# A change to a kernel

A Trainium2 kernel in Tile for eight cores. Each change is traced through the code before it is run; then its result is given, and at the end why.

## The inputs

From the reference program:

~~~python
kernel_name = 'mk_xattn_ffn_d1_seqx_r8_f5a9f1'
~~~

The reference program's inputs, by name, type and shape, before any split over the cores:

~~~text
x: bfloat16 [16, 256, 128]
ctx_1024: bfloat16 [16, 64, 128]
L0_xattn_Wk: bfloat16 [128, 128]
L0_xattn_Wv: bfloat16 [128, 128]
L0_xattn_bv: bfloat16 [128]
L0_xattn_Wq: bfloat16 [128, 128]
L0_xattn_bq: bfloat16 [128]
L0_xattn_Wo: bfloat16 [128, 128]
L0_xattn_bo: bfloat16 [128]
L0_ffn_Wr: bfloat16 [128, 8]
L0_ffn_br: bfloat16 [8]
L0_ffn_W1: bfloat16 [8, 128, 512]
L0_ffn_b1: bfloat16 [8, 512]
L0_ffn_g1: bfloat16 [8, 512]
L0_ffn_be1: bfloat16 [8, 512]
L0_ffn_W2: bfloat16 [8, 512, 128]
L0_ffn_b2: bfloat16 [8, 128]
L0_ffn_g2: bfloat16 [8, 128]
L0_ffn_be2: bfloat16 [8, 128]
~~~

## The kernel

This version passes the check below.

~~~python
import ml_dtypes
import numpy as np
from concourse import mybir
from concourse.libnrt import (
    PhysicalAddress,
    get_dma_mask_from_physical,
    logical_to_physical_core_id,
)
BF = mybir.dt.bfloat16
F16 = mybir.dt.float16
F32 = mybir.dt.float32
U32 = mybir.dt.uint32
AF = mybir.ActivationFunctionType
ALU = mybir.AluOpType
AX = mybir.AxisListType
ET = mybir.EngineType
EPS = 1e-5
CHIP = ("core_a", "core_b", "hbm")
def input_shard_spec():
    return {"x": (CHIP, None, None), "ctx_1024": (CHIP, None, None)}
def _route(arm, src_rank, dst_rank):
    base = arm.logical - arm.logical % 8
    s = logical_to_physical_core_id(base + src_rank, arm.node_id_4, trn_type="TRN2")
    d = logical_to_physical_core_id(base + dst_rank, arm.node_id_4, trn_type="TRN2")
    return PhysicalAddress.from_phys(d, node_id=arm.node_id_4), get_dma_mask_from_physical(s, d)
def kernel(tc, ins, outs):
    nc = tc.nc
    pe, act, dve, pool, sp = nc.tensor, nc.scalar, nc.vector, nc.gpsimd, nc.sync
    W = {k: ins["L0_ffn_" + k] for k in ("Wr", "br", "W1", "b1", "g1", "be1", "W2", "b2", "g2", "be2")}
    A = {k: ins["L0_xattn_" + k] for k in ("Wk", "Wv", "bv", "Wq", "bq", "Wo", "bo")}
    blob = np.zeros((128, 128 * 3 + 12 + 512), np.float32)
    eye = np.eye(128, dtype=np.float32)
    blob[:, 0:128] = eye
    blob[:, 128:256] = eye
    blob[127, 128:256] = -1.0
    blob[:, 255] = 0.0
    blob[0, 256 + 127] = 1.0
    for j in range(4):
        blob[j, 384 + j] = 1.0
        blob[j, 388 + j] = -1.0
        blob[4 + j, 388 + j] = 1.0
        blob[j, 396 + 128 * j:524 + 128 * j] = 1.0
    cdram = nc.inline_tensor(blob.astype(ml_dtypes.bfloat16), name="consts_bf")
    sb_cm = tc.sbuf_pool(name="sb", bufs=1)
    wk_cm = tc.sbuf_pool(name="wk", bufs=2)
    ps_cm = tc.psum_pool(name="ps", bufs=1)
    with sb_cm as sb, wk_cm as wk, ps_cm as ps:
        def T(shape, dt, name):
            return sb.tile(shape, dt, name=name)
        def PS(tag, shape, dt, name):
            return ps.tile(shape, dt, name=name, tag=tag, bufs={"z": 3, "h": 2, "a": 1, "s": 1, "m": 1}[tag])
        C = T([128, 908], BF, "C")
        IB = C[:, 0:128]
        X = T([128, 2, 2, 128], BF, "X")
        CTX = T([128, 128], BF, "CTX")
        WK, WQ, WV, WO = (T([128, 128], BF, n) for n in ("WK", "WQ", "WV", "WO"))
        W1 = T([128, 8, 512], BF, "W1")
        W2 = T([128, 8, 4, 128], BF, "W2")
        W1p = T([128, 8, 512], BF, "W1p")
        W2p = T([128, 8, 4, 128], BF, "W2p")
        GBR = T([16, 512], BF, "GBR")
        BQ = T([128, 2], BF, "BQ")
        BO = T([1, 128], BF, "BO")
        BR = T([1, 8], BF, "BR")
        WR = T([128, 8], BF, "WR")
        G2R = T([8, 128], BF, "G2R")
        FR = T([12, 2, 128], BF, "FR")
        B2R = T([8, 2, 128], BF, "B2R")
        ones = T([128, 128], BF, "ones")
        dve.memset(ones[:], 1.0)
        junk = T([128, 512], BF, "junk")
        dve.memset(junk[:], 0.0)
        IH = T([128, 128], F16, "IH")
        sp.dma_start(out=X[:], in_=ins["x"][:, :, :].rearrange("b (p a) d -> p b a d", a=2))
        act.dma_start(out=WQ[:], in_=A["Wq"][:, :])
        sp.dma_start(out=C[:, 0:396], in_=cdram[:, 0:396])
        act.dma_start(out=WK[:], in_=A["Wk"][:, :])
        act.preload_act_table_set("natural_log_exp_and_others")
        sp.dma_start(out=BQ[:, 0:1], in_=A["bq"][:].rearrange("(p o) -> p o", o=1))
        sp.dma_start(out=CTX[:], in_=ins["ctx_1024"][:, :, :].rearrange("b c d -> (b c) d"))
        sp.dma_start(out=WO[:], in_=A["Wo"][:, :])
        sp.dma_start(out=WV[:], in_=A["Wv"][:, :])
        pool.dma_start(out=BO[:], in_=A["bo"][:].rearrange("(o p) -> o p", o=1))
        pool.dma_start(out=BQ[:, 1:2], in_=A["bv"][:].rearrange("(p o) -> p o", o=1))
        pool.dma_start(out=GBR[0:8, :], in_=W["g1"][:, :])
        pool.dma_start(out=GBR[8:16, :], in_=W["be1"][:, :])
        pool.dma_start(out=W1p[127:128, :, :], in_=W["b1"][:, :].rearrange("(o e) f -> o e f", o=1))
        for e in range(0, 8, 2):
            sp.dma_start(out=W1[:, e:e + 2, :], in_=W["W1"][e:e + 2, :, :].rearrange("e d f -> d e f"))
            if e == 2:
                sp.dma_start(out=W2[:, 0:2], in_=W["W2"][0:2, :, :].rearrange("e (f c) d -> f e c d", c=4))
        for e in range(2, 8, 2):
            sp.dma_start(out=W2[:, e:e + 2], in_=W["W2"][e:e + 2, :, :].rearrange("e (f c) d -> f e c d", c=4))
        pool.dma_start(out=WR[:], in_=W["Wr"][:, :])
        pool.dma_start(out=BR[:], in_=W["br"][:].rearrange("(o p) -> o p", o=1))
        pool.memset(B2R[:], 0.0)
        pool.dma_start(out=C[0:12, 396:908], in_=cdram[0:12, 396:908])
        pool.memset(FR[:], 0.0)
        pool.dma_start(out=B2R[4:8], in_=W["b2"][:, :].rearrange("(g j) d -> j g d", g=2))
        pool.dma_start(out=G2R[:], in_=W["g2"][:, :])
        pool.dma_start(out=FR[4:8], in_=W["g2"][:, :].rearrange("(g j) d -> j g d", g=2))
        pool.dma_start(out=FR[8:12], in_=W["be2"][:, :].rearrange("(g j) d -> j g d", g=2))
        iota = T([128, 8], F32, "iota")
        pool.iota(iota[:], pattern=[[1, 8]], base=0, channel_multiplier=0, allow_small_or_imprecise_dtypes=True)
        eps1 = T([128, 1], F32, "eps1")
        dve.memset(eps1[:], EPS)
        xaT = T([128, 2, 256], F16, "xaT")
        dve.memset(xaT[:], 1.0)
        xnT = T([128, 4, 128], F16, "xnT")
        dve.memset(xnT[:], 1.0)
        VO = T([128, 2, 2, 128], F16, "VO")
        dve.memset(VO[:], 0.0)
        O512 = T([128, 32], BF, "O512")
        dve.memset(O512[:], 1.0 / 512)
        O128 = T([128, 32], BF, "O128")
        dve.memset(O128[:], 1.0 / 128)
        ONEH = T([1, 128], F16, "ONEH")
        dve.memset(ONEH[:], 1.0)
        jp = PS("z", [128, 512], F32, "jp")
        def warm(n, w=512):
            for _ in range(n):
                pe.matmul(jp[:, 0:w], lhsT=junk[:, 0:128], rhs=junk[:, 0:w], start=True, stop=True)
        XA = T([128, 4, 128], F16, "XA")
        XN = T([128, 4, 128], F16, "XN")
        st1 = T([128, 4, 6], F32, "st1")
        mv1 = T([128, 4, 2], F32, "mv1")
        lv1 = T([128, 4], F32, "lv1")
        rs1 = T([128, 4], F32, "rs1")
        P = T([128, 2, 2, 64], F16, "P")
        psm = T([128, 4], F32, "psm")
        nmx = T([128, 4], F32, "nmx")
        rinv = T([128, 4], F32, "rinv")
        PT = T([128, 2, 128], F16, "PT")
        X2 = T([128, 4, 128], F32, "X2")
        st2 = T([128, 4, 6], F32, "st2")
        mv2 = T([128, 4, 2], F32, "mv2")
        lv2s = T([128, 4], F32, "lv2s")
        rs2 = T([128, 4], F32, "rs2")
        def bn(b, src, st):
            for a in range(2):
                dve.bn_stats(st[:, 2 * b + a, :], src(2 * b + a))
        def ag(b, st, mv):
            for i in (2 * b, 2 * b + 1):
                dve.bn_aggr(mv[:, i, :], st[:, i, :])
        def rstd(b, mv, lv, rs):
            r = slice(2 * b, 2 * b + 2)
            act.activation(lv[:, r], mv[:, r, 1], AF.Ln, bias=eps1[:, 0:1])
            act.activation(rs[:, r], lv[:, r], AF.Exp, scale=-0.5)
        def norm(b, out, src, mv, rs):
            for i in (2 * b, 2 * b + 1):
                dve.tensor_scalar(out[:, i, :], src(i), mv[:, i, 0:1], rs[:, i:i + 1], op0=ALU.subtract, op1=ALU.mult)
        def turn(b, src, dst):
            tp = PS("h", [128, 2, 128], F16, "tp")
            for a in range(2):
                pe.transpose(tp[:, a, :], src[:, 2 * b + a, :], IH[:])
            return lambda: act.copy(dst, tp[0:127, :, :])
        xs = lambda i: X[:, i // 2, i % 2, :]
        x2s = lambda i: X2[:, i, :]
        W1P = {}
        def prep_w1(e, tag="z"):
            w1_p = PS(tag, [128, 512], F32, "w1_p")
            pe.matmul(w1_p[:], lhsT=C[:, 128:256], rhs=W1[:, e, :], start=True, stop=True)
            return lambda: act.copy(W1p[0:127, e, :], w1_p[0:127, :])
        GB = T([128, 8, 4, 2], BF, "GB")
        def prep_gb():
            gb_p = PS("m", [128, 4, 16], BF, "gb_p")
            for c in range(4):
                pe.transpose(gb_p[:, c, :], GBR[:, c::4], IB[0:16, 0:16])
            dve.tensor_copy(GB[:].rearrange("p e c s -> p c s e"), gb_p[:].rearrange("p c (s e) -> p c s e", s=2))
        def prep_w2(e):
            pool.tensor_tensor(W2p[:, e], W2[:, e], GB[:, e, :, 0:1].broadcast_to([128, 4, 128]), op=ALU.mult)
        CDB = T([8, 2, 4, 128], BF, "CDB")
        MK = T([8, 4], F32, "MK")
        CDP, CDRP = {}, {}
        def rows_a(g):
            CDP[g] = PS("a", [128, 4, 2], F32, "cd_p")
            for j in range(4):
                for c in range(4):
                    pe.matmul(CDP[g][:, j, :], lhsT=W2[:, 4 * g + j, c, :], rhs=GB[:, 4 * g + j, c, :], start=c == 0, stop=c == 3)
        def rows_b(g):
            CDc = T([128, 2, 4], BF, f"CDc{g}")
            dve.tensor_copy(CDc[:].rearrange("p s j -> p j s"), CDP[g][:])
            CDP[g] = CDc
        def rows_c(g):
            CDRP[g] = PS("a", [8, 128], BF, "cdr_p")
            pe.transpose(CDRP[g][:], CDP[g][:].rearrange("p s j -> p (s j)"), IB)
        def rows_d(g):
            CDR = T([8, 1, 128], BF, f"CDR{g}")
            dve.tensor_tensor(CDR[:, 0, :], CDRP[g][:], B2R[:, g, :], op=ALU.add)
            for j in range(4):
                act.activation(CDB[:, g, j, :], CDR[:, 0, :], AF.Copy, scale=MK[:, j:j + 1])
        G2T = T([128, 8], F32, "G2T")
        DG = T([128, 8, 128], BF, "DG")
        def prep_g2t():
            g2_p = PS("a", [128, 8], BF, "g2_p")
            pe.transpose(g2_p[:], G2R[:], IB[0:8, 0:8])
            dve.tensor_copy(G2T[:], g2_p[:])
        def prep_dg(e):
            act.activation(DG[:, e, :], IB, AF.Copy, scale=G2T[:, e:e + 1])
        WRp = T([128, 8], F16, "WRp")
        def prep_wr():
            wr_p = PS("m", [128, 8], F32, "wr_p")
            pe.matmul(wr_p[:], lhsT=C[:, 128:256], rhs=WR[:], start=True, stop=False)
            pe.matmul(wr_p[:], lhsT=C[0:1, 256:384], rhs=BR[0:1, :], start=False, stop=True)
            dve.tensor_copy(WRp[:], wr_p[:])
        LG = T([128, 4, 8], F32, "LG")
        mx8 = T([128, 4, 8], F32, "mx8")
        ix8 = T([128, 4, 8], U32, "ix8")
        ixf = T([128, 4, 2], F32, "ixf")
        dl = T([128, 4], F32, "dl")
        ex = T([128, 4], F32, "ex")
        gk = T([128, 4, 2], F32, "gk")
        exq = T([128, 4], F32, "exq")
        geq = T([128, 4, 2, 8], F32, "geq")
        gate = T([128, 4, 8], F32, "gate")
        CM = T([128, 2, 2, 2, 12], BF, "CM")
        gte = T([128, 4, 2, 8], F32, "gte")
        def router(part):
            if part == 0:
                lg_p = PS("m", [128, 4, 8], F32, "lg_p")
                for i in range(4):
                    pe.matmul(lg_p[:, i, :], lhsT=xnT[:, i, :], rhs=WRp[:], start=True, stop=True)
                dve.tensor_copy(LG[:], lg_p[:])
            elif part == 1:
                for i in range(4):
                    dve.max(mx8[:, i, :], LG[:, i, :])
                for i in range(4):
                    dve.max_index(ix8[:, i, :], mx8[:, i, :], LG[:, i, :])
                dve.tensor_tensor(dl[:], mx8[:, :, 1], mx8[:, :, 0], op=ALU.subtract)
                dve.tensor_copy(ixf[:], ix8[:, :, 0:2])
                act.activation(ex[:], dl[:], AF.Exp)
            elif part == 2:
                dve.tensor_tensor(geq[:], iota[:].rearrange("p (a k e) -> p a k e", a=1, k=1).broadcast_to([128, 4, 2, 8]), ixf[:].rearrange("p a (k e) -> p a k e", e=1).broadcast_to([128, 4, 2, 8]), op=ALU.is_equal)
                dve.tensor_scalar(exq[:], ex[:], 1.0, None, op0=ALU.add)
            elif part == 3:
                dve.reciprocal(gk[:, :, 0], exq[:])
            elif part == 4:
                dve.tensor_tensor(gk[:, :, 1], gk[:, :, 0], ex[:], op=ALU.mult)
            elif part == 5:
                dve.tensor_tensor(gte[:], geq[:], gk[:].rearrange("p a (k e) -> p a k e", e=1).broadcast_to([128, 4, 2, 8]), op=ALU.mult)
            elif part == 6:
                dve.tensor_tensor(gate[:], gte[:, :, 0, :], gte[:, :, 1, :], op=ALU.add)
            else:
                for g in range(2):
                    dve.tensor_copy(CM[:, :, g, :, 8:12], gate[:, :, 4 * g:4 * g + 4].rearrange("p (b a) e -> p b a e", b=2))
        OUT = T([128, 2, 2, 128], BF, "OUT")
        RCV = T([128, 7, 2, 256], BF, "RCV")
        H, HQ, Z, ST, ACC, WW, WWQ, VEE, R1, R2, S2, MSB, PR, GC = ({} for _ in range(14))
        def mm1(i, hc):
            b, e = i // 8, i % 8
            xr = xnT[:, 2 * b:2 * b + 2, :].rearrange("p a t -> p (a t)")
            if hc == 0:
                H[i] = wk.tile([128, 4, 256], BF, name="H", bufs=4)
                HQ[i] = wk.tile([128, 4, 256], BF, name="HQ", bufs=4)
            hp = PS("h", [128, 2, 256], F32, "hp")
            for k in range(2):
                pe.matmul(hp[:, k, :], lhsT=W1p[:, e, 2 * hc + k::4], rhs=xr, start=True, stop=True)
            act.activation(H[i][:, 2 * hc:2 * hc + 2, :], hp[:], AF.Relu)
        def sq(i, hc):
            hs = slice(2 * hc, 2 * hc + 2)
            eng = pool if hc == 0 and i >= 7 and i < 15 else dve
            eng.tensor_tensor(HQ[i][:, hs, :], H[i][:, hs, :], H[i][:, hs, :], op=ALU.mult)
        def mm2(i):
            g, j, e = i // 4, i % 4, i % 8
            if j % 2 == 0:
                Z[g, j // 2] = PS("z", [128, 2, 256], F32, "zt")
            z = Z[g, j // 2]
            for c in range(4):
                pe.matmul(z[:, j % 2, :], lhsT=W2p[:, e, c, :], rhs=H[i][:, c, :], start=c == 0 and j % 2 == 0, stop=False)
        def stat(i):
            g, j = i // 4, i % 4
            if j == 0:
                ST[g] = PS("s", [128, 2, 2, 4, 32], F32, "st")
            for s, src in ((0, H[i]), (1, HQ[i])):
                for t in range(2):
                    for c in ((0, 1, 2, 3) if s == 0 else (2, 3, 0, 1)):
                        pe.matmul(ST[g][:, t, s, j, :], lhsT=src[:, c, 128 * t:128 * t + 128], rhs=O512[:], start=c == (0, 2)[s], stop=c == (3, 1)[s])
        def s1a(g):
            st = ST[g][:, :, :, :, 0]
            MSB[g] = wk.tile([128, 2, 8], BF, name="MSb")
            msq = wk.tile([128, 2, 4], F32, name="msq")
            ve = wk.tile([128, 2, 4], F32, name="ve")
            lv = wk.tile([128, 2, 4], F32, name="lv")
            VEE[g] = wk.tile([128, 2, 4], F32, name="vee")
            m = wk.tile([128, 2, 4], F32, name="m")
            dve.tensor_copy(m[:], st[:, :, 0, :])
            dve.tensor_tensor(msq[:], m[:], m[:], op=ALU.mult)
            dve.scalar_tensor_tensor(ve[:], st[:, :, 1, :], EPS, msq[:], op0=ALU.add, op1=ALU.subtract)
            dve.tensor_scalar(ve[:], ve[:], EPS, None, op0=ALU.max)
            act.activation(lv[:], ve[:], AF.Ln)
            act.activation(MSB[g][:, :, 4:8], lv[:], AF.Exp, scale=0.5)
            dve.tensor_copy(MSB[g][:, :, 0:4], m[:])
            dve.tensor_scalar(VEE[g][:], ve[:], EPS, None, op0=ALU.mult)
        def s1b(g):
            r1_p = PS("m", [8, 2, 128], BF, "r1_p")
            for t in range(2):
                pe.transpose(r1_p[:, t, :], MSB[g][:, t, :], IB)
            R1[g] = wk.tile([8, 256], BF, name="R1")
            dve.tensor_copy(R1[g][:], r1_p[:].rearrange("p t d -> p (t d)"))
        def s2a(g, k):
            if k == 0:
                WW[g] = wk.tile([128, 4, 256], BF, name="WW")
                WWQ[g] = wk.tile([128, 4, 256], BF, name="WWQ")
            for j in (2 * k, 2 * k + 1):
                pe.matmul(Z[g, k][:, j % 2, :], lhsT=CDB[:, g % 2, j, :], rhs=R1[g][:], start=False, stop=j % 2 == 1)
            ks = slice(2 * k, 2 * k + 2)
            act.activation(WW[g][:, ks, :], Z[g, k][:], AF.Relu)
            dve.tensor_tensor(WWQ[g][:, ks, :], WW[g][:, ks, :], WW[g][:, ks, :], op=ALU.mult)
        def s2b(g):
            S2[g] = PS("m", [128, 2, 2, 4, 32], F32, "s2")
            for j in range(4):
                for s, src in ((0, WW[g]), (1, WWQ[g])):
                    for t in range(2):
                        pe.matmul(S2[g][:, t, s, j, :], lhsT=src[:, j, 128 * t:128 * t + 128], rhs=O128[:], start=True, stop=True)
        LV2, MU2 = {}, {}
        def s2c(g):
            s2 = S2[g][:, :, :, :, 0]
            msq2 = wk.tile([128, 2, 4], F32, name="msq2")
            v2 = wk.tile([128, 2, 4], F32, name="v2")
            LV2[g] = wk.tile([128, 2, 4], F32, name="lv2")
            MU2[g] = wk.tile([128, 2, 4], F32, name="mu2")
            dve.tensor_copy(MU2[g][:], s2[:, :, 0, :])
            dve.tensor_tensor(msq2[:], MU2[g][:], MU2[g][:], op=ALU.mult)
            dve.tensor_tensor(v2[:], s2[:, :, 1, :], msq2[:], op=ALU.subtract)
            dve.scalar_tensor_tensor(v2[:], v2[:], 0.0, VEE[g][:], op0=ALU.max, op1=ALU.add)
            act.activation(LV2[g][:], v2[:], AF.Ln)
            act.activation(LV2[g][:], LV2[g][:], AF.Exp, scale=-0.5)
        def s2d(g):
            b, gg = g // 2, g % 2
            cm = CM[:, b, gg]
            gsl = gate[:, 2 * b:2 * b + 2, 4 * gg:4 * gg + 4]
            dve.tensor_tensor(cm[:, :, 0:4], LV2[g][:], gsl, op=ALU.mult)
            dve.scalar_tensor_tensor(cm[:, :, 4:8], cm[:, :, 0:4], -1.0, MU2[g][:], op0=ALU.mult, op1=ALU.mult)
        def s2e(g):
            r2_p = PS("m", [12, 2, 128], BF, "r2_p")
            for t in range(2):
                pe.transpose(r2_p[:, t, :], CM[:, g // 2, g % 2, t, :], IB)
            R2[g] = wk.tile([12, 256], BF, name="R2")
            dve.tensor_copy(R2[g][:], r2_p[:].rearrange("p t d -> p (t d)"))
        def s3a(g, k, tag="m"):
            if k == 0:
                PR[g] = wk.tile([128, 4, 256], BF, name="PR")
            gc = PS(tag, [128, 2, 256], F32, "gc")
            for kk in range(2):
                pe.matmul(gc[:, kk, :], lhsT=C[0:12, 396 + 128 * (2 * k + kk):524 + 128 * (2 * k + kk)], rhs=R2[g][:], start=True, stop=True)
            ks = slice(2 * k, 2 * k + 2)
            dve.tensor_tensor(PR[g][:, ks, :], gc[:], WW[g][:, ks, :], op=ALU.mult)
        def s3b(g, k):
            gg, b = g % 2, g // 2
            if k == 0:
                if gg == 0:
                    ACC[b] = PS("a", [128, 2, 128], F32, "acc")
                for t in range(2):
                    pe.matmul(ACC[b][:, t, :], lhsT=R2[g][:, 128 * t:128 * t + 128], rhs=FR[:, gg, :], start=gg == 0 and t == 0, stop=False)
            for t in range(2):
                for j in (2 * k, 2 * k + 1):
                    pe.matmul(ACC[b][:, t, :], lhsT=PR[g][:, j, 128 * t:128 * t + 128], rhs=DG[:, 4 * gg + j, :], start=False, stop=gg == 1 and j == 3 and t == 1)
            if gg == 1 and k == 1:
                dve.tensor_tensor(OUT[:, b], ACC[b][:], X2[:, 2 * b:2 * b + 2, :], op=ALU.add)
        def nmax(b, t_p):
            dve.tensor_reduce(nmx[:, 2 * b:2 * b + 2], t_p[:], axis=AX.X, op=ALU.max, negate=True)
        def expo(b, t_p):
            for a in range(2):
                i = 2 * b + a
                act.activation(P[:, b, a, :], t_p[:, a, :], AF.Exp, bias=nmx[:, i:i + 1], accum_out=psm[:, i:i + 1])
        def scores(b, tag):
            t_p = PS(tag, [128, 2, 64], F32, "t_p")
            for a in range(2):
                pe.matmul(t_p[:, a, :], lhsT=xaT[:, b, 128 * a:128 * a + 128], rhs=MQ[:, 64 * b:64 * b + 64], start=True, stop=True)
            return t_p
        def ptrans(b):
            pt_p = PS("h", [128, 128], F16, "pt_p")
            pe.transpose(pt_p[:], P[:, b].rearrange("p a k -> p (a k)"), IH[:])
            dve.tensor_copy(PT[:, b, :], pt_p[:])
            dve.reciprocal(rinv[:, 2 * b:2 * b + 2], psm[:, 2 * b:2 * b + 2])
        def attend(b):
            o_p = PS("s", [128, 2, 128], F32, "o_p")
            pe.matmul(o_p[:], lhsT=PT[:, b, :], rhs=VO[:, b], start=True, stop=True)
            for a in range(2):
                i = 2 * b + a
                dve.scalar_tensor_tensor(X2[:, i, :], o_p[:, a, :], rinv[:, i:i + 1], X[:, b, a, :], op0=ALU.mult, op1=ALU.add)
        with tc.manual_schedule(engines={ET.PE, ET.Activation, ET.DVE, ET.Pool}):
            warm(6)
            bn(0, xs, st1)
            ag(0, st1, mv1)
            rstd(0, mv1, lv1, rs1)
            WQC = T([128, 128], F16, "WQC")
            dve.tensor_tensor(WQC[:, 0:127], WQ[:, 0:127], WQ[:, 127:128].broadcast_to([128, 127]), op=ALU.subtract)
            dve.tensor_copy(WQC[:, 127:128], BQ[:, 0:1])
            dve.tensor_copy(IH[:], IB)
            dve.tensor_copy(MK[:], C[0:8, 388:392])
            dve.bn_stats(st1[:, 2, :], X[:, 1, 0, :])
            norm(0, XA, xs, mv1, rs1)
            gt_p = PS("m", [128, 128], F32, "gt_p")
            pe.matmul(gt_p[:], lhsT=WK[:], rhs=WQC[:], start=True, stop=True)
            cT_p = PS("a", [128, 128], BF, "cT_p")
            pe.transpose(cT_p[:], CTX[:], IB)
            wo_p = PS("s", [128, 128], BF, "wo_p")
            pe.transpose(wo_p[:], WO[:], IB)
            GT = T([128, 128], F16, "GT")
            act.mul(GT[:], gt_p[:], float(1.0 / np.sqrt(128.0)))
            cdup = T([128, 2, 2, 64], BF, "cdup")
            act.copy(cdup[:], cT_p[:].rearrange("p (b o k) -> p b o k", b=2, o=1).broadcast_to([128, 2, 2, 64]))
            woT = T([128, 128], BF, "woT")
            act.copy(woT[:], wo_p[:])
            m_p = PS("m", [128, 128], F32, "m_p")
            pe.matmul(m_p[:], lhsT=GT[:], rhs=cdup[:, :, 0, :], start=True, stop=True)
            x0 = turn(0, XA, xaT[0:127, 0, :].rearrange("p (a t) -> p a t", a=2))
            dve.bn_stats(st1[:, 3, :], X[:, 1, 1, :])
            MQ = T([128, 128], F16, "MQ")
            dve.tensor_copy(MQ[:], m_p[:])
            ag(1, st1, mv1)
            x0()
            rstd(1, mv1, lv1, rs1)
            t0 = scores(0, "s")
            nmax(0, t0)
            hv_p = PS("m", [128, 128], F32, "hv_p")
            pe.matmul(hv_p[:], lhsT=WV[:], rhs=woT[:], start=True, stop=True)
            HV = T([128, 128], F16, "HV")
            act.copy(HV[:], hv_p[:])
            vo_p = PS("a", [128, 2, 128], F32, "vo_p")
            for b in range(2):
                pe.matmul(vo_p[:, b, :], lhsT=BQ[:, 1:2].broadcast_to([128, 128]), rhs=woT[:], start=True, stop=False)
                pe.matmul(vo_p[:, b, :], lhsT=ones[0:1, :], rhs=BO[0:1, :], start=False, stop=False)
                pe.matmul(vo_p[:, b, :], lhsT=cdup[:, b].rearrange("p a k -> p (a k)"), rhs=HV[:], start=False, stop=True)
            expo(0, t0)
            for a in range(2):
                act.copy(VO[64 * a:64 * a + 64, :, a, :], vo_p[64 * a:64 * a + 64, :, :])
            norm(1, XA, xs, mv1, rs1)
            ptrans(0)
            x1 = turn(1, XA, xaT[0:127, 1, :].rearrange("p (a t) -> p a t", a=2))
            w0 = prep_w1(0)
            w0()
            attend(0)
            x1()
            w1 = prep_w1(1)
            w1()
            bn(0, x2s, st2)
            ag(0, st2, mv2)
            rstd(0, mv2, lv2s, rs2)
            t1 = scores(1, "m")
            nmax(1, t1)
            expo(1, t1)
            norm(0, XN, x2s, mv2, rs2)
            w2 = prep_w1(2)
            warm(2)
            prep_gb()
            n0 = turn(0, XN, xnT[0:127, 0:2, :])
            n0()
            w2()
            prep_w2(0)
            prep_w2(1)
            for i in range(17):
                q, r = i // 4, i % 4
                if q >= 1 and r == 1:
                    s1a(q - 1)
                if i < 16:
                    mm1(i, 0)
                    sq(i, 0)
                if i < 16:
                    mm1(i, 1)
                if i == 1:
                    ptrans(1)
                if i < 5:
                    prep_w1(3 + i, "a")()
                if i == 2:
                    bn(1, x2s, st2)
                    ag(1, st2, mv2)
                    rstd(1, mv2, lv2s, rs2)
                    prep_wr()
                if i == 3:
                    n1 = turn(1, XN, xnT[0:127, 2:4, :])
                    n1()
                if 2 <= i < 8:
                    prep_w2(i)
                if i == 3:
                    prep_g2t()
                if 4 <= i < 8:
                    prep_dg(2 * i - 8)
                    prep_dg(2 * i - 7)
                if i == 4:
                    router(0)
                if i == 5:
                    router(1)
                if i in (4, 6):
                    rows_c(i // 2 - 2)
                    rows_d(i // 2 - 2)
                if q >= 1 and r == 2:
                    s2a(q - 1, 0)
                if q >= 1 and r == 3:
                    s2b(q - 1)
                    s2c(q - 1)
                if i == 6:
                    router(2)
                    router(3)
                if i < 16:
                    sq(i, 1)
                if i == 1:
                    attend(1)
                if i == 2:
                    norm(1, XN, x2s, mv2, rs2)
                if i == 6:
                    for part in (4, 5, 6, 7):
                        router(part)
                if q >= 1 and r == 2:
                    s2a(q - 1, 1)
                if q >= 2 and r == 0:
                    s2e(q - 2)
                if i >= 1:
                    mm2(i - 1)
                if q >= 2 and r == 0:
                    s3a(q - 2, 0)
                if i >= 1:
                    stat(i - 1)
                if q >= 2 and r == 0:
                    s3a(q - 2, 1)
                    s3b(q - 2, 0)
                if q >= 2 and r == 1:
                    s3b(q - 2, 1)
                if i in (3, 5):
                    rows_a(i // 2 - 1)
                    rows_b(i // 2 - 1)
                if q >= 1 and r == 1:
                    s1b(q - 1)
                if q >= 1 and r == 3:
                    s2d(q - 1)
            s1a(3)
            s3b(2, 1)
            s1b(3)
            s2a(3, 0)
            s2a(3, 1)
            s2b(3)
            s2c(3)
            s2d(3)
            s2e(3)
            s3a(3, 0)
            s3a(3, 1, "h")
            s3b(3, 0)
            s3b(3, 1)
        o = outs[0][:, :, :].rearrange("(r b) (p a) d -> p r b (a d)", b=2, a=2)
        n_in = None
        with tc.collective(replica_groups=[list(range(8))], shared_outs=[RCV[:]], sems=1) as cc:
            (recv,) = cc.sems
            for arm in tc.SwitchCoreId([ET.Pool, ET.SP], n=256):
                rank = arm.logical % 8
                if rank:
                    pa, mask = _route(arm, rank, 0)
                    cc.remote_dma(RCV[:, rank - 1], OUT[:].rearrange("p b a d -> p b (a d)"), remote_sem=recv, pid=pa.pnc, routing_id=pa.rid, dma_engine_mask=mask)
                else:
                    total = sum(_route(arm, r, 0)[1].bit_count() for r in range(1, 8))
                    cc.wait_entry_barrier(synchronizes=[RCV[:]])
                    cc.wait_inc(recv, total, acquire=[RCV[:]])
                    sp.dma_start(out=o[:, 0], in_=OUT[:].rearrange("p b a d -> p b (a d)"))
                    sp.dma_start(out=o[:, 1:8], in_=RCV[:])
~~~

## The check

Each version is built for the chip and then run in the instruction-level simulator with its race detector on. The run must end, and the outputs must be finite and agree with the reference within bounds. A version can fail by a data race, a semaphore race, a deadlock, NaN or inf, wrong values, a read of memory that it has not written, or a refusal by the build. The simulator fills memory that was never written with NaN and refuses most reads of bytes that still belong to an earlier tile. Tile gives a tile its slot at its first write; tiles of one tag take their slots in the order in which the code first writes them, while other ready work may be reordered; a deadlock over slots is found when the kernel is built.

## Change 1, to the kernel above

~~~diff
--- before.py
+++ after.py
@@ -76,10 +76,10 @@
         sp.dma_start(out=C[:, 0:396], in_=cdram[:, 0:396])
         act.dma_start(out=WK[:], in_=A["Wk"][:, :])
         act.preload_act_table_set("natural_log_exp_and_others")
-        sp.dma_start(out=BQ[:, 0:1], in_=A["bq"][:].rearrange("(p o) -> p o", o=1))
         sp.dma_start(out=CTX[:], in_=ins["ctx_1024"][:, :, :].rearrange("b c d -> (b c) d"))
         sp.dma_start(out=WO[:], in_=A["Wo"][:, :])
         sp.dma_start(out=WV[:], in_=A["Wv"][:, :])
+        pool.dma_start(out=BQ[:, 0:1], in_=A["bq"][:].rearrange("(p o) -> p o", o=1))
         pool.dma_start(out=BO[:], in_=A["bo"][:].rearrange("(o p) -> o p", o=1))
         pool.dma_start(out=BQ[:, 1:2], in_=A["bv"][:].rearrange("(p o) -> p o", o=1))
         pool.dma_start(out=GBR[0:8, :], in_=W["g1"][:, :])
@@ -173,22 +173,24 @@
         MK = T([8, 4], F32, "MK")
         CDP, CDRP = {}, {}
         def rows_a(g):
-            CDP[g] = PS("a", [128, 4, 2], F32, "cd_p")
+            if g == 0:
+                CDP[0] = PS("a", [128, 2, 4, 2], F32, "cd_p")
             for j in range(4):
                 for c in range(4):
-                    pe.matmul(CDP[g][:, j, :], lhsT=W2[:, 4 * g + j, c, :], rhs=GB[:, 4 * g + j, c, :], start=c == 0, stop=c == 3)
-        def rows_b(g):
-            CDc = T([128, 2, 4], BF, f"CDc{g}")
-            dve.tensor_copy(CDc[:].rearrange("p s j -> p j s"), CDP[g][:])
-            CDP[g] = CDc
-        def rows_c(g):
-            CDRP[g] = PS("a", [8, 128], BF, "cdr_p")
-            pe.transpose(CDRP[g][:], CDP[g][:].rearrange("p s j -> p (s j)"), IB)
-        def rows_d(g):
-            CDR = T([8, 1, 128], BF, f"CDR{g}")
-            dve.tensor_tensor(CDR[:, 0, :], CDRP[g][:], B2R[:, g, :], op=ALU.add)
-            for j in range(4):
-                act.activation(CDB[:, g, j, :], CDR[:, 0, :], AF.Copy, scale=MK[:, j:j + 1])
+                    pe.matmul(CDP[0][:, g, j, :], lhsT=W2[:, 4 * g + j, c, :], rhs=GB[:, 4 * g + j, c, :], start=c == 0, stop=c == 3)
+        def rows_b():
+            CDc = T([128, 2, 2, 4], BF, "CDc")
+            dve.tensor_copy(CDc[:].rearrange("p g s j -> p g j s"), CDP[0][:])
+            CDP[1] = CDc
+        def rows_c():
+            CDRP[0] = PS("a", [8, 2, 128], BF, "cdr_p")
+            for g in range(2):
+                pe.transpose(CDRP[0][:, g, :], CDP[1][:, g].rearrange("p s j -> p (s j)"), IB)
+        CDR = T([8, 2, 128], BF, "CDR")
+        def rows_d():
+            dve.tensor_tensor(CDR[:], CDRP[0][:], B2R[:], op=ALU.add)
+        def rows_e(j):
+            act.activation(CDB[:, :, j, :], CDR[:], AF.Copy, scale=MK[:, j:j + 1])
         G2T = T([128, 8], F32, "G2T")
         DG = T([128, 8, 128], BF, "DG")
         def prep_g2t():
@@ -196,7 +198,7 @@
             pe.transpose(g2_p[:], G2R[:], IB[0:8, 0:8])
             dve.tensor_copy(G2T[:], g2_p[:])
         def prep_dg(e):
-            act.activation(DG[:, e, :], IB, AF.Copy, scale=G2T[:, e:e + 1])
+            pool.tensor_scalar(DG[:, e, :], IB, G2T[:, e:e + 1], None, op0=ALU.mult)
         WRp = T([128, 8], F16, "WRp")
         def prep_wr():
             wr_p = PS("m", [128, 8], F32, "wr_p")
@@ -258,7 +260,7 @@
             act.activation(H[i][:, 2 * hc:2 * hc + 2, :], hp[:], AF.Relu)
         def sq(i, hc):
             hs = slice(2 * hc, 2 * hc + 2)
-            eng = pool if hc == 0 and i >= 7 and i < 15 else dve
+            eng = pool if hc == 0 and i >= 9 and i < 15 else dve
             eng.tensor_tensor(HQ[i][:, hs, :], H[i][:, hs, :], H[i][:, hs, :], op=ALU.mult)
         def mm2(i):
             g, j, e = i // 4, i % 4, i % 8
@@ -287,6 +289,10 @@
             dve.tensor_tensor(msq[:], m[:], m[:], op=ALU.mult)
             dve.scalar_tensor_tensor(ve[:], st[:, :, 1, :], EPS, msq[:], op0=ALU.add, op1=ALU.subtract)
             dve.tensor_scalar(ve[:], ve[:], EPS, None, op0=ALU.max)
+            S1[g] = m, ve, lv
+        S1 = {}
+        def s1c(g):
+            m, ve, lv = S1[g]
             act.activation(lv[:], ve[:], AF.Ln)
             act.activation(MSB[g][:, :, 4:8], lv[:], AF.Exp, scale=0.5)
             dve.tensor_copy(MSB[g][:, :, 0:4], m[:])
@@ -297,15 +303,22 @@
                 pe.transpose(r1_p[:, t, :], MSB[g][:, t, :], IB)
             R1[g] = wk.tile([8, 256], BF, name="R1")
             dve.tensor_copy(R1[g][:], r1_p[:].rearrange("p t d -> p (t d)"))
-        def s2a(g, k):
+        def s2u(g, k):
+            for j in (2 * k, 2 * k + 1):
+                pe.matmul(Z[g, k][:, j % 2, :], lhsT=CDB[:, g % 2, j, :], rhs=R1[g][:], start=False, stop=j % 2 == 1)
+        def s2a(g, k, e1=act, e2=dve):
             if k == 0:
                 WW[g] = wk.tile([128, 4, 256], BF, name="WW")
                 WWQ[g] = wk.tile([128, 4, 256], BF, name="WWQ")
-            for j in (2 * k, 2 * k + 1):
-                pe.matmul(Z[g, k][:, j % 2, :], lhsT=CDB[:, g % 2, j, :], rhs=R1[g][:], start=False, stop=j % 2 == 1)
             ks = slice(2 * k, 2 * k + 2)
-            act.activation(WW[g][:, ks, :], Z[g, k][:], AF.Relu)
-            dve.tensor_tensor(WWQ[g][:, ks, :], WW[g][:, ks, :], WW[g][:, ks, :], op=ALU.mult)
+            if e1 is act:
+                act.activation(WW[g][:, ks, :], Z[g, k][:], AF.Relu)
+            else:
+                dve.tensor_scalar(WW[g][:, ks, :], Z[g, k][:], 0.0, None, op0=ALU.max)
+            if e2 is act:
+                act.activation(WWQ[g][:, ks, :], WW[g][:, ks, :], AF.Square)
+            else:
+                e2.tensor_tensor(WWQ[g][:, ks, :], WW[g][:, ks, :], WW[g][:, ks, :], op=ALU.mult)
         def s2b(g):
             S2[g] = PS("m", [128, 2, 2, 4, 32], F32, "s2")
             for j in range(4):
@@ -323,7 +336,10 @@
             dve.tensor_tensor(msq2[:], MU2[g][:], MU2[g][:], op=ALU.mult)
             dve.tensor_tensor(v2[:], s2[:, :, 1, :], msq2[:], op=ALU.subtract)
             dve.scalar_tensor_tensor(v2[:], v2[:], 0.0, VEE[g][:], op0=ALU.max, op1=ALU.add)
-            act.activation(LV2[g][:], v2[:], AF.Ln)
+            V2[g] = v2
+        V2 = {}
+        def s2l(g):
+            act.activation(LV2[g][:], V2[g][:], AF.Ln)
             act.activation(LV2[g][:], LV2[g][:], AF.Exp, scale=-0.5)
         def s2d(g):
             b, gg = g // 2, g % 2
@@ -386,10 +402,9 @@
             rstd(0, mv1, lv1, rs1)
             WQC = T([128, 128], F16, "WQC")
             dve.tensor_tensor(WQC[:, 0:127], WQ[:, 0:127], WQ[:, 127:128].broadcast_to([128, 127]), op=ALU.subtract)
+            dve.bn_stats(st1[:, 2, :], X[:, 1, 0, :])
+            dve.tensor_copy(IH[:], IB)
             dve.tensor_copy(WQC[:, 127:128], BQ[:, 0:1])
-            dve.tensor_copy(IH[:], IB)
-            dve.tensor_copy(MK[:], C[0:8, 388:392])
-            dve.bn_stats(st1[:, 2, :], X[:, 1, 0, :])
             norm(0, XA, xs, mv1, rs1)
             gt_p = PS("m", [128, 128], F32, "gt_p")
             pe.matmul(gt_p[:], lhsT=WK[:], rhs=WQC[:], start=True, stop=True)
@@ -402,54 +417,55 @@
             cdup = T([128, 2, 2, 64], BF, "cdup")
             act.copy(cdup[:], cT_p[:].rearrange("p (b o k) -> p b o k", b=2, o=1).broadcast_to([128, 2, 2, 64]))
             woT = T([128, 128], BF, "woT")
-            act.copy(woT[:], wo_p[:])
+            dve.tensor_copy(woT[:], wo_p[:])
+            x0 = turn(0, XA, xaT[0:127, 0, :].rearrange("p (a t) -> p a t", a=2))
+            x0()
             m_p = PS("m", [128, 128], F32, "m_p")
             pe.matmul(m_p[:], lhsT=GT[:], rhs=cdup[:, :, 0, :], start=True, stop=True)
-            x0 = turn(0, XA, xaT[0:127, 0, :].rearrange("p (a t) -> p a t", a=2))
             dve.bn_stats(st1[:, 3, :], X[:, 1, 1, :])
             MQ = T([128, 128], F16, "MQ")
             dve.tensor_copy(MQ[:], m_p[:])
-            ag(1, st1, mv1)
-            x0()
-            rstd(1, mv1, lv1, rs1)
-            t0 = scores(0, "s")
-            nmax(0, t0)
-            hv_p = PS("m", [128, 128], F32, "hv_p")
+            hv_p = PS("h", [128, 128], F32, "hv_p")
             pe.matmul(hv_p[:], lhsT=WV[:], rhs=woT[:], start=True, stop=True)
             HV = T([128, 128], F16, "HV")
             act.copy(HV[:], hv_p[:])
+            ag(1, st1, mv1)
+            t0 = scores(0, "s")
+            nmax(0, t0)
+            rstd(1, mv1, lv1, rs1)
             vo_p = PS("a", [128, 2, 128], F32, "vo_p")
             for b in range(2):
-                pe.matmul(vo_p[:, b, :], lhsT=BQ[:, 1:2].broadcast_to([128, 128]), rhs=woT[:], start=True, stop=False)
+                pe.matmul(vo_p[:, b, :], lhsT=cdup[:, b].rearrange("p a k -> p (a k)"), rhs=HV[:], start=True, stop=False)
                 pe.matmul(vo_p[:, b, :], lhsT=ones[0:1, :], rhs=BO[0:1, :], start=False, stop=False)
-                pe.matmul(vo_p[:, b, :], lhsT=cdup[:, b].rearrange("p a k -> p (a k)"), rhs=HV[:], start=False, stop=True)
+                pe.matmul(vo_p[:, b, :], lhsT=BQ[:, 1:2].broadcast_to([128, 128]), rhs=woT[:], start=False, stop=True)
             expo(0, t0)
-            for a in range(2):
-                act.copy(VO[64 * a:64 * a + 64, :, a, :], vo_p[64 * a:64 * a + 64, :, :])
             norm(1, XA, xs, mv1, rs1)
+            dve.tensor_copy(VO[0:64, :, 0, :], vo_p[0:64, :, :])
+            dve.tensor_copy(VO[64:128, :, 1, :], vo_p[64:128, :, :])
             ptrans(0)
-            x1 = turn(1, XA, xaT[0:127, 1, :].rearrange("p (a t) -> p a t", a=2))
             w0 = prep_w1(0)
             w0()
             attend(0)
+            x1 = turn(1, XA, xaT[0:127, 1, :].rearrange("p (a t) -> p a t", a=2))
             x1()
             w1 = prep_w1(1)
             w1()
             bn(0, x2s, st2)
             ag(0, st2, mv2)
             rstd(0, mv2, lv2s, rs2)
+            dve.tensor_copy(MK[:], C[0:8, 388:392])
+            w2 = prep_w1(2)
+            prep_gb()
+            w2()
             t1 = scores(1, "m")
+            norm(0, XN, x2s, mv2, rs2)
+            warm(1)
             nmax(1, t1)
-            expo(1, t1)
-            norm(0, XN, x2s, mv2, rs2)
-            w2 = prep_w1(2)
-            warm(2)
-            prep_gb()
             n0 = turn(0, XN, xnT[0:127, 0:2, :])
             n0()
-            w2()
             prep_w2(0)
             prep_w2(1)
+            w3 = prep_w1(3, "a")
             for i in range(17):
                 q, r = i // 4, i % 4
                 if q >= 1 and r == 1:
@@ -457,11 +473,13 @@
                 if i < 16:
                     mm1(i, 0)
                     sq(i, 0)
-                if i < 16:
                     mm1(i, 1)
+                if i == 0:
+                    w3()
+                    expo(1, t1)
                 if i == 1:
                     ptrans(1)
-                if i < 5:
+                if 1 <= i < 5:
                     prep_w1(3 + i, "a")()
                 if i == 2:
                     bn(1, x2s, st2)
@@ -475,21 +493,21 @@
                     prep_w2(i)
                 if i == 3:
                     prep_g2t()
-                if 4 <= i < 8:
-                    prep_dg(2 * i - 8)
-                    prep_dg(2 * i - 7)
+                if i == 7:
+                    for e in range(8):
+                        prep_dg(e)
                 if i == 4:
                     router(0)
                 if i == 5:
                     router(1)
-                if i in (4, 6):
-                    rows_c(i // 2 - 2)
-                    rows_d(i // 2 - 2)
-                if q >= 1 and r == 2:
-                    s2a(q - 1, 0)
+                if q >= 1 and r == 1:
+                    s1c(q - 1)
+                if q >= 2 and r == 1:
+                    s3a(q - 2, 1)
                 if q >= 1 and r == 3:
                     s2b(q - 1)
                     s2c(q - 1)
+                    s2l(q - 1)
                 if i == 6:
                     router(2)
                     router(3)
@@ -502,35 +520,55 @@
                 if i == 6:
                     for part in (4, 5, 6, 7):
                         router(part)
+                if i == 16:
+                    s2e(2)
+                    mm2(15)
+                    stat(15)
+                    s3a(2, 0)
+                    break
+                if i >= 1:
+                    mm2(i - 1)
                 if q >= 1 and r == 2:
+                    s2u(q - 1, 0)
+                    s2a(q - 1, 0)
+                    s2u(q - 1, 1)
                     s2a(q - 1, 1)
                 if q >= 2 and r == 0:
                     s2e(q - 2)
-                if i >= 1:
-                    mm2(i - 1)
-                if q >= 2 and r == 0:
-                    s3a(q - 2, 0)
+                if q >= 2 and r == 1:
+                    s3b(q - 2, 0)
+                if i == 5:
+                    rows_c()
+                    rows_d()
+                    for j in range(4):
+                        rows_e(j)
                 if i >= 1:
                     stat(i - 1)
                 if q >= 2 and r == 0:
-                    s3a(q - 2, 1)
-                    s3b(q - 2, 0)
+                    s3a(q - 2, 0)
                 if q >= 2 and r == 1:
                     s3b(q - 2, 1)
-                if i in (3, 5):
-                    rows_a(i // 2 - 1)
-                    rows_b(i // 2 - 1)
+                if i == 4:
+                    rows_a(0)
+                    rows_a(1)
+                    rows_b()
                 if q >= 1 and r == 1:
                     s1b(q - 1)
                 if q >= 1 and r == 3:
                     s2d(q - 1)
             s1a(3)
+            s1c(3)
+            s3b(2, 0)
+            s1b(3)
+            s3a(2, 1)
+            s2u(3, 0)
+            s2u(3, 1)
+            s2a(3, 0, act, dve)
+            s2a(3, 1, dve, act)
             s3b(2, 1)
-            s1b(3)
-            s2a(3, 0)
-            s2a(3, 1)
             s2b(3)
             s2c(3)
+            s2l(3)
             s2d(3)
             s2e(3)
             s3a(3, 0)
~~~

### Trace

1. The diff, in order.
- `BQ[:, 0:1]` is loaded from the pool queue instead of sp.
- `rows_a` to `rows_e`: one `cd_p` [128,2,4,2] and one `cdr_p` [8,2,128] (tag "a"), with CDc, CDR and CDB covering both g.
- `prep_dg` moves to pool as `tensor_scalar`.
- `sq` uses pool from i=9.
- s1a splits into s1a/s1c, s2a into s2u/s2a with engine choices, s2c into s2c/s2l.
- Prologue: woT and VO copies go to dve, hv_p moves to tag "h", vo_p's matmuls are reordered, and MK, x0, x1, prep_gb, w2, nmax and expo(1) move.
- Loop: w3 is drawn ahead; prep_dg, rows_*, s1c, s2a, s3a, s3b and mm2 move; i=16 breaks early. The tail is reordered.

2. BQ. Column 0 is read by `dve.tensor_copy(WQC[:, 127:128], BQ[:, 0:1])` and column 1 by vo_p's broadcast matmul. Both columns still have one DMA each, and Tile places the waits. The two destinations differ, so the shared pool queue needs no completion order between them.

3. rows_*. `rows_a(0)` creates CDP[0], and `rows_a(1)` writes its second half before `rows_b()` reads. Each (g,j) pair runs c=0..3 to its end before the next `start`, so clearing the bank's bits harms no open group: the cleared sums are finished, and the Trainium skill's PSUM page says that bits, not data, are cleared. The copy pairs `p g j s` with [128,2,4,2]. `CDP[1] = CDc` is set before `rows_c()` reads `CDP[1][:, g]`. Each transpose gives 8 rows (s, then j) by 128.
- `rows_d` adds [8,2,128] to B2R [8,2,128]; B2R is memset and its rows 4:8 are loaded.
- `rows_e(j)` writes CDB[:, :, j, :], shape [8,2,128], from CDR of that shape with `scale=MK[:, j:j + 1]`. MK is now copied before the loop; rows_e runs at i=5, and the first reader of CDB is s2u(0,0) at i=6.

4. Tag "a", one slot, in code order: cT_p (read by cdup), vo_p (read by the two VO copies), w1_p 3 (read by `w3()` at i=0), 4 at i=1, 5 at i=2, 6 then g2_p at i=3, 7 then cd_p at i=4, cdr_p at i=5, ACC[0] at i=9, ACC[1] after the loop. Does a PE write wait on a reader issued behind it? Before i=1's w1_p, `w3()` is already on act behind mm1(0,1)'s Relu, which needs only earlier PE work. cd_p is read by rows_b at i=4 before rows_c at i=5. ACC[0]'s last reader is the OUT add in s3b(1,1) at i=13. No cycle.

5. Tag "m", one slot: gt_p, m_p, gb_p, t_p of t1, wr_p, lg_p, r1_p and so on. t1 is held from before the loop until `expo(1, t1)` at i=0. The next "m" tile is wr_p at i=2, so nothing gets between. gb_p is read inside prep_gb, ahead of scores(1).
- A middle round: r1_p(1) is at the end of i=9, after s3a(0,1)'s gc is read by dve; nothing is drawn at i=10; S2[1] is at i=11; r2_p(1) then gc at i=12; gc at i=13, then r1_p(2).
- The end: at i=16 r2_p(2), gc; then r1_p(3), gc of s3a(2,1), S2[3], r2_p(3), gc. Each is read by dve before the next draw.

6. Tags "s", "h" and "z". "s": wo_p is read by the dve woT copy before scores(0,"s"); t0 is read by nmax and expo before attend(0); attend(1) at i=1 precedes ST[0] in stat(0). s1a(g) still reads both halves of ST[g] before stat(4g+4) at the same trip's end. "h" has two slots; x0's tp is read by `x0()` before hv_p is drawn, and HV is copied next.
- "z" has three: jp keeps one until `warm(1)`, and w1_p 0 and 1 are both copied before w1_p 2. Z[0,0] at i=1, Z[0,1] at i=3, Z[1,0] at i=5. s2a(0,*) at i=6 frees two before Z[1,1] at i=7. With mm2(5) now ahead of s2u at i=6, it writes Z[1,0], already held, so no fourth slot is asked for.

7. Prologue across engines. DVE runs norm(0), woT, bn_stats, MQ, ag(1), nmax(0), norm(1), VO copies, PT. Act runs GT, cdup, x0, HV, rstd(1), expo(0). HV waits on hv_p, which needs woT; MQ waits on m_p, which needs GT and cdup; rstd(1) needs ag(1); norm(1) needs rstd(1). PE's order is gt, cT, wo, tp, m_p, hv_p, scores, vo_p. Every edge points to something earlier. IH is copied before turn(0) reads it. xaT row 127 keeps its memset 1.0.
- vo_p: the three terms are the same; the first now has `start=True` and the last `stop=True`. b=1's start comes after b=0 is complete. VO[0:64, :, 0, :] against vo_p[0:64, :, :] is [64,2,128] on both sides, and the zero blocks are memset.

8. s1a/s1c. `S1[g] = m, ve, lv` precedes s1c(g) in the same trip (5, 9, 13) or tail, and `S1 = {}` is bound before any call. lv is written by Ln before Exp reads it; VEE is written in s1c and read by s2c two trips later. MSB is complete before s1b. V2 is likewise set in s2c before s2l, and LV2 is written before s2d. With two wk slots each, group g+2 comes after group g's readers.

9. s2u/s2a. At i=6 each Z bank gets mm2 (trips 1 to 4), then CDB·R1 without start, then Relu. R1(0) is from i=5, and CDB from rows_e at i=5. Does the later s3a order overwrite WW? WW[0] is born at i=6 and last read at i=9; WW[2] takes its slot at i=14. WW[3] replaces WW[1], last read at i=13. PR[2] starts at i=16, while PR[0] was last read at i=9. s3b(2,0) needs only PR half 0, and s3b(2,1) follows s3a(2,1).

10. Tail engines. s2a(3,1,dve,act): `dve.tensor_scalar(WW.., Z.., 0.0, None, op0=ALU.max)` has one PSUM input and SBUF output, and is a Relu. `AF.Square` then reads SBUF on act. Act has Relu k=0 then Square k=1; dve has WWQ k=0 then max k=1: no cycle. Could Square miss the preloaded set? The Trainium skill says that a pass puts a load before an activation that needs one; the exact membership of Square is not printed, so a small doubt stays over cost only.

11. prep_dg on pool: DG, IB and G2T are all SBUF, so the rule against PSUM on GpSimd holds. G2T is written by dve at i=3; all eight DG are issued at i=7, and the first reader is s3b(0,0) at i=9. Each core reads its own 16 partitions. `sq` for i=7 and 8 on dve computes the same product.

12. Break at i=16. The passed-over lines are s2e(2), mm2(15), stat(15) and s3a(2,0), all present in the branch. s3a(2,1), s3b(2,0) and s3b(2,1) appear in the tail, the last before s3b(3,0). s1a(3) follows stat(15). prep_w1 covers e=0,1,2, then 3 by w3, then 4..7 at i=1..4; W1p[3] is written at i=0, ahead of mm1(3,0). OUT(1) is still written by s3b(3,1), and the collective is untouched.

13. No fault is left. The riskiest new access is t1 held in the single "m" bank across into the loop; `expo(1, t1)` at i=0, ahead of prep_wr at i=2, closes it. The forecast is a pass, with a small remainder for a builder rule on the new engine operands.

Verdict before the run: it passes the check (chance of passing: 88 in 100).

### Result

The version passed the check.

## Why change 1 passed

A near version deadlocked:

~~~text
concourse.bass_interp.DeadlockException: Deadlock detected!
Tile w1_p_464 (needed by I-465, InstMatmult from kernel.py::162) is waiting for a slot of tag 'a' of pool 'ps' (bufs=1); all of that tag's slots are held by cd_p_436.
If the tiles on a line above must be live at the same time, raise bufs= for their tag or give some of them another tag.
Core 0, ins I-466, InstTensorCopy from kernel.py::163 deadlocked waiting for instruction I-465, InstMatmult from kernel.py::162 to complete in instruction I-466
Core 0, ins I-468, InstMatmult from kernel.py::155 deadlocked waiting for instruction I-465, InstMatmult from kernel.py::162 to start in instruction I-468
[cut]
~~~

From that version to this one:

~~~diff
--- before.py
+++ after.py
@@ -492,8 +492,6 @@
                 if 2 <= i < 8:
                     prep_w2(i)
-                if i == 5:
+                if i == 3:
                     prep_g2t()
-                    for j in range(4):
-                        rows_e(j)
                 if i == 7:
                     for e in range(8):
@@ -540,7 +538,9 @@
                 if q >= 2 and r == 1:
                     s3b(q - 2, 0)
-                if i == 4:
+                if i == 5:
                     rows_c()
                     rows_d()
+                    for j in range(4):
+                        rows_e(j)
                 if i >= 1:
                     stat(i - 1)
@@ -549,8 +549,8 @@
                 if q >= 2 and r == 1:
                     s3b(q - 2, 1)
-                if i in (2, 3):
-                    rows_a(i - 2)
-                    if i == 3:
-                        rows_b()
+                if i == 4:
+                    rows_a(0)
+                    rows_a(1)
+                    rows_b()
                 if q >= 1 and r == 1:
                     s1b(q - 1)
~~~

Tag "a" of pool `ps` has one slot, so the easiest break is a PSUM tile held across trips while another "a" tile is drawn. `prep_w1(3 + i, "a")()` draws one at each trip from 1 to 4. The passing version writes `cd_p` only at i=4, after that trip's `w1_p`, and runs `rows_a(0)`, `rows_a(1)` and `rows_b()` back to back. `rows_b` copies it to SBUF before the next "a" tile, `cdr_p`, at i=5.

The near version wrote `cd_p` in `rows_a(0)` at i=2 and released it only through `rows_b()` at i=3. Between them, trip 3 draws `w1_p` for e=6. The message says so: `w1_p_464`, needed by I-465, waits for the slot held by `cd_p_436`. `rows_a(1)` and `rows_b` lie later in the written order, and PE is under `tc.manual_schedule`, so the matmuls that must finish before the release stand behind I-465. I-466 is the copy of the stalled tile; I-468 is likely a transpose of `turn(1, XN, ...)`. The deciding rule is the message's bufs=1 together with the code's written order. The deadlock is found while building, so nothing reaches a chip.

The trace in hindsight. Step 4 decided it: it listed the owners of tag "a" as "7 then cd_p at i=4, cdr_p at i=5" and placed the read by `rows_b` before `rows_c`. Recounted, that order is right, and it is the order the near version broke at i=3. Step 13 names t1 on "m" as the riskiest access; the near run failed on `cd_p` in "a", which step 4 had already closed. The pass settles, for the simulator, step 13's doubt over a builder rule on the new operands; step 10's doubt over `AF.Square` was of cost only, which the check does not judge. Their behaviour on a chip was not run.

To carry over. When a change makes a PSUM tile span several calls on a one-slot tag under a manual schedule, list every draw of that tag between the tile's first write and its last read, trip by trip; a draw there deadlocks when work that must finish before the tile's release stands behind it on the same in-order engine.
